# A change to a kernel

A Trainium2 kernel in raw Bass. Each change is traced through the code before it is run; then its result is given, and at the end why.

## The inputs

From the reference program:

~~~python
kernel_name = 'mk_decoder_preln_d4_seqx_r8_3357f6'
~~~

The reference program's inputs, by name, type and shape:

~~~text
x: float32 [8, 128, 128]
ctx_1024: float32 [8, 128, 128]
mask_BxSxS2_bf0: bool [8, 128, 128]
L0_attn_Wq: float32 [128, 1024]
L0_attn_Wkv: float32 [128, 64]
L0_attn_null_kv: float32 [64]
L0_attn_Wout: float32 [1024, 128]
L0_xattn_Wk: float32 [128, 128]
L0_xattn_bk: float32 [128]
L0_xattn_Wq: float32 [128, 128]
L0_xattn_bq: float32 [128]
L0_xattn_Wv: float32 [128, 128]
L0_xattn_bv: float32 [128]
L0_xattn_W1: float32 [128, 512]
L0_xattn_b1: float32 [512]
L0_xattn_W2: float32 [512, 128]
L0_xattn_b2: float32 [128]
L0_ffn_w_gate: float32 [512, 128]
L0_ffn_w_up: float32 [512, 128]
L0_ffn_w_down: float32 [128, 512]
L1_attn_in_proj_w: float32 [644, 128]
L1_attn_conv_w: float32 [384, 4]
L1_attn_conv_b: float32 [384]
L1_attn_init_states: float32 [4, 64, 64]
L1_attn_dt_bias: float32 [4]
L1_attn_A_log: float32 [4]
L1_attn_D: float32 [4]
L1_attn_norm_w: float32 [256]
L1_attn_out_proj_w: float32 [128, 256]
L1_xattn_wq_w: float32 [128, 128]
L1_xattn_wq_b: float32 [128]
L1_xattn_wk_w: float32 [128, 128]
L1_xattn_wk_b: float32 [128]
L1_xattn_wv_w: float32 [128, 128]
L1_xattn_wv_b: float32 [128]
L1_xattn_wo_w: float32 [128, 128]
L1_xattn_wo_b: float32 [128]
L1_ffn_router_scale: float32 [128]
L1_ffn_router_w: float32 [128, 8]
L1_ffn_gating_w: float32 [8, 2, 256, 128]
L1_ffn_linear_w: float32 [8, 256, 128]
L1_ffn_per_expert_scale: float32 [8]
L2_attn_Wq: float32 [128, 768]
L2_attn_Wk: float32 [128, 768]
L2_attn_Wv: float32 [128, 1536]
L2_attn_Wg: float32 [128, 1536]
L2_attn_Wo: float32 [1536, 128]
L2_attn_conv_q: float32 [768, 4]
L2_attn_conv_k: float32 [768, 4]
L2_attn_conv_v: float32 [1536, 4]
L2_attn_Wgk: float32 [128, 12]
L2_attn_Wb: float32 [128, 12]
L2_attn_b_b: float32 [12]
L2_attn_A_log: float32 [12]
L2_attn_dt_bias: float32 [12]
L2_attn_g_norm_weight: float32 [128]
L2_xattn_w_q: float32 [128, 128]
L2_xattn_b_q: float32 [128]
L2_xattn_w_k: float32 [128, 128]
L2_xattn_b_k: float32 [128]
L2_xattn_w_v: float32 [128, 128]
L2_xattn_b_v: float32 [128]
L2_xattn_w_o: float32 [128, 128]
L2_xattn_b_o: float32 [128]
L2_ffn_router_w: float32 [64, 128]
L2_ffn_correction_bias: float32 [64]
L2_ffn_up_w: float32 [64, 128, 64]
L2_ffn_down_w: float32 [64, 64, 128]
L2_ffn_shared_up_w: float32 [128, 256]
L2_ffn_shared_down_w: float32 [256, 128]
L3_attn_w_r: float32 [128, 128]
L3_attn_w_k: float32 [128, 128]
L3_attn_w_v: float32 [128, 128]
L3_attn_w_g: float32 [128, 128]
L3_attn_w_o: float32 [128, 128]
L3_attn_time_maa_k: float32 [128]
L3_attn_time_maa_v: float32 [128]
L3_attn_time_maa_r: float32 [128]
L3_attn_time_maa_g: float32 [128]
L3_attn_time_decay: float32 [16]
L3_attn_time_faaaa: float32 [16]
L3_attn_ln_g: float32 [128]
L3_attn_ln_b: float32 [128]
L3_xattn_Wq: float32 [128, 128]
L3_xattn_Wk: float32 [128, 128]
L3_xattn_Wv: float32 [128, 128]
L3_xattn_Wo: float32 [128, 128]
L3_ffn_W1: float32 [8, 128, 512]
L3_ffn_b1: float32 [8, 512]
L3_ffn_W2: float32 [8, 512, 128]
L3_ffn_b2: float32 [8, 128]
L3_ffn_Wr: float32 [128, 8]
L3_ffn_br: float32 [8]
~~~

## The kernel

This version passes the check below. Parts that the changes do not touch are left out, as marked.

~~~python
import numpy as np
import concourse.bass as bass
from concourse import mybir
F32 = mybir.dt.float32
BF16 = mybir.dt.bfloat16
U8 = mybir.dt.uint8
ALU = mybir.AluOpType
ACT = mybir.ActivationFunctionType
X = mybir.AxisListType.X
B, T, D = 8, 128, 128
H, HD = 16, 8
TOK = B * T
HALF = 512
# ... lines 14 to 21 left out
def pipeline(engine, step, per, lag, units=None):
# ... lines 23 to 43 left out
    def sb(self, name, shape, dtype=F32):
        return self.nc.alloc_sbuf_tensor(f"{self.name}_{name}", shape, dtype)
# ... lines 46 to 51 left out
        at, rows, cols = self.places[name]
# ... lines 53 to 55 left out
def bc(ap, axis, n):
    a = ap.unsqueeze(axis)
    shape = list(a.shape)
    shape[axis] = n
    return a.to_broadcast(shape)
def rows_of(ap, n):
    return ap.rearrange("p (a b) -> p a b", a=n)
# ... lines 63 to 91 left out
def begin(nc, g, loads):
    with nc.Block() as block:
# ... lines 94 to 99 left out
            def _(dve):
                dve.wait_ge(g.const.loaded, 16)
                nc.vector.tensor_copy(g.ident_bf[:], g.ident)
                for i in range(4):
                    part = slice(32 * i, 32 * i + 32)
                    nc.vector.tensor_copy(g.corner_bf[part, :], g.ident[part, part])
# ... lines 106 to 111 stand in the diff
class Norm:
    def __init__(self, nc, g, st, ahead=False, name="norm_"):
        self.nc, self.g = nc, g
        name = "ahead_" if ahead else name
        (self.var_ready, self.rstd_ready, self.h_ready, self.turned, self.hT_kept) = (
            st.sem(name + s) for s in ("var_ready", "rstd_ready", "h_ready", "turned", "hT_kept"))
# ... lines 118 to 126 left out
    def take_moments(self, dve, half, eps=1e-5):
# ... lines 128 to 136 left out
        b = slice(4 * half, 4 * half + 4)
        nc.vector.tensor_scalar(self.var[:, b], self.moments[:, b, 1], eps, None, ALU.add).then_inc(self.var_ready, 1)
    def invert(self, pool, half):
        if half < self.rooted:
            return
        b = slice(4 * half, 4 * half + 4)
        pool.wait_ge(self.var_ready, half + 1 - self.rooted)
        self.nc.gpsimd.tensor_tensor(self.rstd[:, b], self.var[:, b], self.power[:, b], ALU.pow).then_inc(self.rstd_ready, 1)
    def scale(self, dve, half):
# ... lines 146 to 150 left out
        for n in range(4 * half, 4 * half + 4):
            nc.vector.tensor_scalar(g.h[:, n, :], g.x[:, n, :], self.moments[:, n, 0:1], self.rstd[:, n:n + 1],
                                    ALU.subtract, ALU.mult).then_inc(self.h_ready, 1)
    def turn(self, pe, half, bank):
        if half < self.kept:
            return
        for j in range(4):
            if half >= self.scaled:
                pe.wait_ge(self.h_ready, 4 * (half - self.scaled) + j + 1)
            last = self.nc.tensor.transpose(bank[:, j * T:(j + 1) * T], self.g.h[:, 4 * half + j, :], self.g.ident)
        last.then_inc(self.turned, 1)
    def await_turned(self, engine, half):
        if half >= self.kept:
            engine.wait_ge(self.turned, half + 1 - self.kept)
    def keep(self, act, half, bank):
# ... lines 166 to 168 left out
        self.nc.scalar.activation(self.g.hT[:, half * HALF:(half + 1) * HALF], bank[:], ACT.Copy).then_inc(self.hT_kept, 1)
# ... lines 170 to 172 left out
def multi_query_attention(nc, g, w, st):
    NH, DH, Q = 16, 64, 4
    UNITS = B * NH // Q
    SCALE = DH ** -0.5
    W = T + 2
    norm, ahead = Norm(nc, g, st), Norm(nc, g, st, ahead=True)
    qT, kvT, kv = st.sb("qT", [128, NH // 2, TOK]), st.sb("kvT", [128, B, W]), st.sb("kv", [T, B, DH])
    causal, null_wide = st.sb("causal", [T, W], BF16), st.sb("null_wide", [128, T])
    top, shift, sums, inv = (st.sb(s, [T, 4, Q]) for s in ("top", "shift", "sums", "inv"))
    p, pT, oT = st.sb("p", [T, 4, Q, W]), st.sb("pT", [T, 3, Q * T]), st.sb("oT", [128, 4, 2 * T])
    (made, kept_act, kept_dve, null_ready, null_done, scored, shifted, exped, inverted, normed, turned, pT_kept_act,
     pT_kept_dve, mixed, oT_kept, projected, added) = (
        st.sem(s) for s in ("made", "kept_act", "kept_dve", "null_ready", "null_done", "scored", "shifted", "exped",
                            "inverted", "normed", "turned", "pT_kept_act", "pT_kept_dve", "mixed", "oT_kept",
                            "projected", "added"))
    bank = g.bank
# ... lines 189 to 208 left out
    def queries(i):
        j, half = (Q0.index(i), 0) if i in Q0 else (Q1.index(i), 1)
        return qT[:, j, half * HALF:(half + 1) * HALF]
# ... lines 212 to 216 left out
    with nc.Block() as block:
# ... lines 218 to 240 left out
        def _(pe):
            def make(i, lhsT, half):
                if i >= 4:
                    await_kept(pe, i - 4)
                nc.tensor.matmul(part(i)[:], lhsT, g.hT[:, half * HALF:(half + 1) * HALF], start=True, stop=True).then_inc(made, 1)
# ... lines 246 to 255 left out
            def scores(s):
# ... lines 257 to 267 left out
                if s >= 3:
                    pe.wait_ge(exped, s - 2)
                for a in range(2):
                    nc.tensor.matmul(bank[k + a][:, 0:2 * W], g.ident_bf[:], bc(causal[:], 1, 2), start=True, stop=False,
                                     skip_group_check=True)
                for j in range(2):
                    for a in range(2):
                        last = nc.tensor.matmul(bank[k + a][:, j * W:(j + 1) * W],
                                                qT[64 * a:64 * a + 64, 2 * q + j, n * T:(n + 1) * T],
                                                kvT[64 * a:64 * a + 64, n, :], start=False, stop=True,
                                                skip_group_check=True)
                last.then_inc(scored, 1)
            def turn(m):
# ... lines 281 to 285 left out
                last.then_inc(turned, 1)
            def mix(m):
# ... lines 288 to 295 left out
                last.then_inc(mixed, 1)
            def project(h):
                if h in LAST_OUT:
                    pe.wait_ge(oT_kept, 2 * h + 2)
                    pe.wait_ge(exped, (30, 32, 32)[h - 13])
# ... lines 301 to 336 left out
            def turn_context(half):
                if half == 0:
                    pe.wait_ge(g.ctx_loaded, 16)
                    pe.wait_ge(exped, 31)
# ... lines 341 to 343 left out
            for s in range(2, UNITS + 6):
# ... lines 345 to 352 left out
                if s == 32:
                    pe.wait_ge(exped, 30)
# ... lines 355 to 364 left out
        def _(act):
            def keep_hT(half):
                act.wait_ge(norm.turned, half + 1)
                nc.scalar.activation(g.hT[:, half * HALF:(half + 1) * HALF], part(3 * half)[:], ACT.Copy).then_inc(kept_act, 1)
# ... lines 369 to 371 left out
            def weigh(s):
                act.wait_ge(shifted, s + 1)
                if s >= 4:
                    act.wait_ge(turned, s - 3)
                k = 2 * (s % 3)
                for a in range(2):
                    for j in range(2):
                        i = 2 * a + j
                        last = nc.scalar.activation(p[:, s % 4, i, 0:T + 1], bank[k + a][:, j * W:j * W + T + 1], ACT.Exp,
                                                    bias=shift[:, s % 4, i:i + 1], scale=SCALE,
                                                    accum_out=sums[:, s % 4, i:i + 1])
                last.then_inc(exped, 1)
            def keep_turned(m):
                act.wait_ge(turned, m + 1)
                if m >= 3:
                    act.wait_ge(mixed, m - 2)
# ... lines 388 to 407 left out
            for half in range(2):
                act.wait_ge(ctx_turned, half + 1)
                nc.scalar.activation(g.ctxT[:, half * HALF:(half + 1) * HALF], bank[half][:], ACT.Copy)
        @block.vector
        def _(dve):
            def keep_keys(i, half):
                dve.wait_ge(made, MADE.index(i) + 1)
                nc.vector.tensor_copy(keys(half), rows_of(part(i)[:], 4)).then_inc(kept_dve, 1)
# ... lines 416 to 418 left out
            def keep_values(i, half):
                dve.wait_ge(made, MADE.index(i) + 1)
                nc.vector.tensor_tensor(kv[:, 4 * half:4 * half + 4, :], rows_of(part(i)[:, 0:4 * DH], 4),
                                        bc(w["null_row"][:, 0:DH], 1, 4), ALU.subtract).then_inc(kept_dve, 1)
            def find_shift(s):
                dve.wait_ge(scored, s + 1)
                nc.vector.tensor_reduce(top[:, s % 4, :].rearrange("p (a j) -> p a j", a=2), both_banks(s), X, ALU.max)
                dve.drain()
                nc.vector.tensor_scalar(shift[:, s % 4, :], top[:, s % 4, :], -SCALE, None, ALU.mult).then_inc(shifted, 1)
            def invert(m):
                dve.wait_ge(exped, m + 1)
                nc.vector.reciprocal(inv[:, m % 4, :], sums[:, m % 4, :]).then_inc(inverted, 1)
            def keep_turned(m):
                dve.wait_ge(turned, m + 1)
                if m >= 3:
                    dve.wait_ge(mixed, m - 2)
                nc.vector.tensor_copy(pT[:, m % 3, :], tps[:]).then_inc(pT_kept_dve, 1)
            def keep_mixed(m):
                dve.wait_ge(mixed, m + 1)
# ... lines 438 to 467 left out
            for s in range(2, UNITS + 6):
# ... lines 469 to 481 left out
                if s == 29:
                    dve.wait_ge(norm.turned, 2)
                    ahead.scale(dve, 0)
    g.norm_scaled, g.norm_kept = 1, 1
def small_head_attention(nc, g, w, st, scale, keys_from, shared_mask=None, per_sequence=False, out_weight=None):
    LAST = B + 4
    G = 4
    split = Norm.is_kept(g)
    FIRST = HALF // 2 if split else HALF
    carries = out_weight is not None
# ... lines 492 to 510 stand in the diff
    k_bank_too = bank[3]
    masked = per_sequence or shared_mask is not None
    if per_sequence:
        places = st.sb("places", [128, 4, T], BF16)
    elif masked:
# ... lines 516 to 518 left out
    mix, o_bank, top_bank = bank[0], bank[1][:, 0:T], bank[3][:, 0:T]
    turned_bank, out_bank = bank[4], bank[5][:, 0:D]
    hT_bank, q_bank, k_bank, v_bank = (bank[0], bank[4]), (bank[2], bank[7]), (bank[1], bank[6]), (bank[7], bank[5])
    keys_here = keys_from is g.hT
    last_bias = "bo" in w.places and out_weight is not None
    def half_of(t, half):
        return t[:, half * HALF:(half + 1) * HALF]
    with nc.Block() as block:
# ... lines 527 to 530 left out
        def _(pool):
            def scale_mask(n):
                nc.gpsimd.tensor_scalar(g.mask_parts[:, n, :, :], g.mask8[:, n, :, :], NEG, None, ALU.mult).then_inc(mask_ready, 1)
            if per_sequence:
                nc.gpsimd.memset(places[:], 0.0)
                pool.drain()
                for m in range(4):
# ... lines 538 to 547 stand in the diff
                scale_mask(0)
                scale_mask(1)
            for b in range(4):
                nc.gpsimd.memset(values[:, b, :, :], 0.0)
            pool.drain()
            nc.gpsimd.memset(counters[:, 0:32, :], 1.0).then_inc(cleared, 1)
            for b in range(4, B):
                nc.gpsimd.memset(values[:, b, :, :], 0.0)
            pool.drain()
            nc.gpsimd.memset(counters[:, 32:64, :], 1.0).then_inc(cleared, 1)
            if per_sequence:
# ... lines 559 to 566 stand in the diff
            if per_sequence:
                for n in range(5, B):
                    scale_mask(n)
            if carries:
                ahead.invert(pool, 0)
        @block.tensor
        def _(pe):
            def make_first_keys():
                nc.tensor.matmul(k_bank[0][:, 0:FIRST], w["wk"], keys_from[:, 0:FIRST], start=True, stop=True).then_inc(k_made, 1)
                if split:
                    nc.tensor.matmul(k_bank_too[:, 0:HALF - FIRST], w["wk"], keys_from[:, FIRST:HALF],
                                     start=True, stop=True).then_inc(k_made_too, 1)
            def make_more_keys():
                nc.tensor.matmul(k_bank[1][:], w["wk"], half_of(keys_from, 1), start=True, stop=True).then_inc(k_made, 1)
            def make_values(half):
                nc.tensor.matmul(v_bank[half][:], g.ident, bc(w["bv"], 1, 4), start=True, stop=False, skip_group_check=True)
                for j in range(4):
                    b = 4 * half + j
                    last = nc.tensor.matmul(v_bank[half][:, j * D:(j + 1) * D], g.ctxT[:, b * T:(b + 1) * T], w["wv"],
                                            start=False, stop=True, skip_group_check=True)
                last.then_inc(v_made, 1)
            def make_queries(half):
                norm.await_kept(pe, half)
                if half == 1:
                    pe.wait_ge(v_kept, 1)
                nc.tensor.matmul(q_bank[half][:], w["wq"], half_of(g.hT, half), start=True, stop=True).then_inc(q_made, 1)
            def turn_shared_mask():
                nc.tensor.matmul(mask_banks[0][:, 0:T], shared_mask, g.ident_bf[:], start=True, stop=True).then_inc(mask_made, 1)
                pe.wait_ge(copies_ready, 1)
# ... lines 596 to 598 left out
                last.then_inc(mask_made, 1)
            def repeat_turned_mask():
                pe.wait_ge(mask_kept, 1)
                for m in range(4):
                    last = nc.tensor.matmul(mask_banks[2][:, m * T:(m + 1) * T], copies[:, m, :, :].rearrange("p i q -> p (i q)"),
                                            mask_turned[:], start=True, stop=True)
                last.then_inc(mask_made, 1)
# ... lines 606 to 619 stand in the diff
                    pe.wait_ge(oT_kept, n - 3)
                if per_sequence:
                    if n == 0:
                        pe.wait_ge(places_ready, 1)
                    pe.wait_ge(mask_ready, n + 1)
                    for m in range(4):
                        for i in range(G):
                            rows = slice(32 * i, 32 * i + 32)
                            nc.tensor.matmul(score[i][:], places[rows, m, :], bc(g.mask_parts[rows, n, m, :], 1, 4),
                                             start=(m == 0), stop=False, skip_group_check=True)
                elif masked:
                    if n == 0:
                        pe.wait_ge(mask_kept, 3)
                    for m in range(4):
                        for i in range(G):
                            rows = slice(32 * i, 32 * i + 32)
                            nc.tensor.matmul(rows_of(score[i][:], 4)[:, :, 32 * m:32 * m + 32], by_key[rows, m, :],
# ... lines 637 to 650 stand in the diff
                if n >= 2:
                    pe.wait_ge(normed, n - 1)
                if n >= 4 and out_weight is not None:
                    pe.wait_ge(added, n - 3)
                if masked:
                    for m in range(4):
                        for i in range(G):
                            rows = slice(32 * i, 32 * i + 32)
                            part = g.mask_parts[rows, n, m, :] if per_sequence else by_query[rows, m, :]
                            nc.tensor.matmul(rows_of(flip[i][:], 4)[:, :, 32 * m:32 * m + 32], part,
                                             bc(g.corner_bf[rows, :], 1, 4), start=(m == 0), stop=False, skip_group_check=True)
                for r in range(4):
# ... lines 663 to 677 stand in the diff
                    pe.wait_ge(topped, G * (n + 2) + 1)
                for R in range(2):
                    for s in range(2):
                        for j in range(4):
                            h = 8 * R + 2 * j + s
                            last = nc.tensor.matmul(mix[32 * j:32 * j + 32, R * T:(R + 1) * T], values[:, n, h, :],
                                                    pT[:, n % 2, h, :], start=(s == 0), stop=(s == 1))
                last.then_inc(mixed, 1)
            def turn_out(n):
                pe.wait_ge(normed, n + 1)
                if n + 3 < B:
                    pe.wait_ge(topped, G * (n + 3) + 2)
                if n >= 1:
                    pe.wait_ge(oT_kept, n)
                nc.tensor.transpose(o_bank, o[:].rearrange("p m s d -> p (m s d)"), g.ident).then_inc(o_turned, 1)
            def turn_top(n):
                pe.wait_ge(topped, G * (n + 1))
                nc.tensor.transpose(top_bank, top[:], g.ident).then_inc(top_turned, 1)
            def project(n):
                pe.wait_ge(oT_kept, n + 1)
                if n + 3 < B:
                    pe.wait_ge(exped, G * (n + 3) + 2)
# ... lines 700 to 702 left out
            def turn_mixed(n):
                pe.wait_ge(raw_kept, n + 1)
                if n + 1 < B:
                    pe.wait_ge(exped, G * (n + 1) + 1)
                if n >= 1:
                    pe.wait_ge(normed, n)
                for R in range(2):
                    last = nc.tensor.transpose(turned_bank[:, R * T:(R + 1) * T], raw[:, R, :], g.ident)
                last.then_inc(turned, 1)
# ... lines 712 to 728 left out
            if shared_mask is not None:
                pe.wait_ge(mask_kept, 3)
# ... lines 731 to 740 left out
            for k in range(1, LAST):
# ... lines 742 to 753 left out
                if carries and k == B + 1:
                    ahead.turn(pe, 0, score[2])
# ... lines 756 to 758 left out
        def _(act):
            def keep_keys():
                act.wait_ge(shift_ready, 1)
                act.wait_ge(k_made, 1)
                for r in range(4):
                    nc.scalar.activation(ks[:, r, 0:FIRST], k_bank[0][:, 0:FIRST], ACT.Identity, bias=shift[:, r:r + 1],
# ... lines 765 to 771 stand in the diff
            def keep_values(half):
                act.wait_ge(cleared, half + 1)
                act.wait_ge(v_made, half + 1)
                nc.scalar.activation(slots[:, 32 * half:32 * half + 32], v_bank[half][:].rearrange("p (m s d) -> p m s d", s=2, d=HD),
                                     ACT.Copy).then_inc(v_kept, 1)
            def weigh(n, banks):
                if n >= 2:
                    act.wait_ge(mixed, n - 1)
                for i in banks:
                    act.wait_ge(flipped, G * n + i + 1)
                    nc.scalar.activation(pT[:, n % 2, 4 * i:4 * i + 4, :], rows_of(flip[i][:], 4), ACT.Exp,
                                         scale=scale).then_inc(exped, 1)
# ... lines 784 to 786 left out
            def keep_raw(n):
                act.wait_ge(mixed, n + 1)
                nc.scalar.activation(raw[:], rows_of(mix[:, 0:2 * T], 2), ACT.Copy).then_inc(raw_kept, 1)
# ... lines 790 to 806 left out
            for k in range(1, LAST):
# ... lines 808 to 815 left out
                if carries and k == B + 2:
                    ahead.keep(act, 0, score[2])
        @block.vector
        def _(dve):
            def keep_shared_mask():
                nc.vector.tensor_copy(copies[:], bc(g.ident_bf[:].rearrange("p (m q) -> p m q", m=4), 2, 4)).then_inc(copies_ready, 1)
                for m, (out, cols) in enumerate(((mask_turned[:], T), (by_query[:].rearrange("p m k -> p (m k)"), HALF),
                                                 (by_key[:].rearrange("p m k -> p (m k)"), HALF))):
                    dve.wait_ge(mask_made, m + 1)
                    nc.vector.tensor_copy(out, mask_banks[m][:, 0:cols]).then_inc(mask_kept, 1)
            def keep_keys():
                dve.wait_ge(shift_ready, 1)
                dve.wait_ge(k_made_too, 1)
                for r in range(4):
                    nc.vector.tensor_scalar(ks[:, r, FIRST:HALF], k_bank_too[:, 0:HALF - FIRST], g.in_group[:, r:r + 1], shift[:, r:r + 1],
                                            ALU.mult, ALU.add).then_inc(k_kept_by_dve, 1)
            def find_top(n):
                if n >= 1:
# ... lines 834 to 844 stand in the diff
                nc.vector.reciprocal(inv[:], heads[:, :, 2 * HD:2 * HD + 2])
                dve.drain()
                nc.vector.tensor_tensor(o[:], heads[:, :, 0:2 * HD].rearrange("p m (s d) -> p m s d", s=2),
                                        bc(inv[:], 3, HD), ALU.mult).then_inc(normed, 1)
            def add(n):
                if n == 0 and last_bias:
                    dve.wait_ge(biased, 1)
                dve.wait_ge(projected, n + 1)
                nc.vector.tensor_tensor(g.x[:, n, :], g.x[:, n, :], out_bank, ALU.add).then_inc(added, 1)
            if shared_mask is not None:
                keep_shared_mask()
            if split:
                keep_keys()
            norm.take_moments(dve, 0)
# ... lines 859 to 864 stand in the diff
                    dve.drain()
                    ahead.take_moments(dve, 0)
                if carries and k == 9:
                    norm.await_turned(dve, 1)
                    ahead.scale(dve, 0)
# ... lines 870 to 875 stand in the diff
                    normalise(k - 2)
    if carries:
        g.norm_scaled, g.norm_kept = 1, 1
    return oT, ks
def cross_attention(nc, g, w, st):
    small_head_attention(nc, g, w, st, HD ** -0.5, g.ctxT, out_weight=w["wo"])
def masked_cross_attention(nc, g, w, st):
    small_head_attention(nc, g, w, st, HD ** -0.5, g.ctxT, per_sequence=True, out_weight=w["wo"])
def attention_with_mlp(nc, g, w, st):
    NJ = 4
    bank = g.bank
# ... lines 887 to 889 left out
    ternary, rows = TernaryWeights(nc, g, st), QuantisedRows(nc, g, st)
    with nc.Block() as block:
# ... lines 892 to 895 left out
        def _(pe):
            def raise_to(m):
# ... lines 898 to 900 left out
                nc.tensor.matmul(bank[m % 6][:], w["w1"][:, j * 128:(j + 1) * 128],
                                 oT[:, half * HALF:(half + 1) * HALF], start=True, stop=True).then_inc(up, 1)
# ... lines 903 to 924 left out
        def _(act):
            for m in range(2 * NJ):
                j, half = m % NJ, m // NJ
                act.wait_ge(up, m + 1)
                nc.scalar.activation(hid[:, j, half * HALF:(half + 1) * HALF], bank[m % 6][:], ACT.Gelu,
                                     bias=w["b1"][:, j:j + 1]).then_inc(kept, 1)
        @block.vector
        def _(dve):
            def add(half):
                b = slice(4 * half, 4 * half + 4)
                dve.wait_ge(down, half + 1)
                nc.vector.tensor_tensor(g.x[:, b, :], g.x[:, b, :], rows_of(bank[6 + half][:], 4), ALU.add)
# ... lines 937 to 951 left out
class TernaryWeights:
    def __init__(self, nc, g, st):
        self.nc, self.g, self.w = nc, g, g.packs["L0_ffn"]
        self.rowsum, self.unit_inv = st.sb("rowsum", [128, 3]), st.sb("unit_inv", [128, 3])
        self.wf = st.sb("wf", [128, 3, HALF])
        self.summed, self.means, self.unit_ready = (st.sem(s) for s in ("rows_summed", "means", "unit_ready"))
    def sum_rows(self, dve):
        nc, w, rowsum = self.nc, self.w, self.rowsum
        dve.wait_ge(w.loaded, 16)
        for j, name in enumerate(("gate", "up", "down")):
            nc.vector.tensor_reduce(rowsum[:, j:j + 1], w[name], X, ALU.add, apply_absolute_value=True)
        dve.drain()
        nc.vector.tensor_scalar(rowsum[:], rowsum[:], 1.0 / (HALF * D), None, ALU.mult).then_inc(self.summed, 1)
# ... lines 965 to 967 left out
    def round_weights(self, dve, bank):
# ... lines 969 to 977 left out
        nc.vector.tensor_scalar(wf[:], wf[:], ROUND, ROUND, ALU.add, ALU.subtract)
# ... lines 979 to 1007 left out
class SoftmaxRouter:
    E = 8
    def __init__(self, nc, g, w, st):
        self.nc, self.g, self.w = nc, g, w
        E = self.E
# ... lines 1013 to 1015 left out
        self.made, self.centered, self.exped, self.routed, self.combine_turned, self.combT_kept, self.biases = (
            st.sem(s) for s in ("made", "centered", "exped", "routed", "combine_turned", "combT_kept", "biases"))
# ... lines 1018 to 1039 left out
    def scalar(self, act):
        act.wait_ge(self.centered, 1)
        self.nc.scalar.activation(self.logit[:], self.logit[:], ACT.Exp).then_inc(self.exped, 1)
    def keep_weights(self, act):
        act.wait_ge(self.combine_turned, 1)
        for half in range(2):
# ... lines 1046 to 1048 left out
    def vector(self, dve):
# ... lines 1050 to 1059 left out
        nc.vector.tensor_tensor(logit[:], logit[:], best[:, :, 0:1].to_broadcast([T, B, E]),
                                ALU.subtract).then_inc(self.centered, 1)
        dve.wait_ge(self.exped, 1)
# ... lines 1063 to 1071 left out
        for half in range(2):
            b = slice(4 * half, 4 * half + 4)
            self.nc.vector.tensor_tensor(self.g.x[:, b, :], self.g.x[:, b, :], rows_of(self.g.bank[6 + half][:], 4), ALU.add)
class RenormedRouter:
    E = 8
    def __init__(self, nc, g, w, st):
        self.nc, self.g, self.w = nc, g, w
        E = self.E
# ... lines 1080 to 1084 left out
        self.power_set, self.squared, self.rms_ready, self.router_ready, self.made, self.centered, self.exped = (
            st.sem(s) for s in ("power_set", "squared", "rms_ready", "router_ready", "made", "centered", "exped"))
# ... lines 1087 to 1099 left out
    def scalar(self, act):
        act.wait_ge(self.centered, 1)
        self.nc.scalar.activation(self.logit[:], self.logit[:], ACT.Exp).then_inc(self.exped, 1)
# ... lines 1103 to 1113 left out
    def vector(self, dve):
# ... lines 1115 to 1125 left out
        nc.vector.tensor_tensor(logit[:], logit[:], best[:, :, 0:1].to_broadcast([T, B, E]),
                                ALU.subtract).then_inc(self.centered, 1)
        dve.wait_ge(self.exped, 1)
# ... lines 1129 to 1141 left out
class GroupedRouter:
    E, G, SCALE = 64, 8, 2.5
    def __init__(self, nc, g, w, st):
        self.nc, self.g, self.w = nc, g, w
        E, G = self.E, self.G
        self.combine = st.sb("combine", [T, B, E])
        self.score, self.biased, self.chosen, self.rest = (st.sb(s, [T, B, E]) for s in ("score", "biased", "chosen", "rest"))
# ... lines 1149 to 1169 left out
    def score_groups(self, dve, half):
        nc, G = self.nc, self.G
        score, biased, chosen, rest = (self.of(t, half) for t in (self.score, self.biased, self.chosen, self.rest))
# ... lines 1173 to 1188 left out
        nc, G = self.nc, self.G
# ... lines 1190 to 1205 left out
    def choose_experts(self, dve, half):
        nc = self.nc
        biased, rest, best = (self.of(t, half) for t in (self.biased, self.rest, self.best))
# ... lines 1209 to 1214 left out
    def weigh_experts(self, dve, half):
        nc = self.nc
        score, chosen, rest, combine = (self.of(t, half) for t in (self.score, self.chosen, self.rest, self.combine))
# ... lines 1218 to 1231 left out
def many_experts(nc, g, w, st):
    SHARED, TILES, AHEAD, BATCH, RING = 2, 32, 20, 4, 3
# ... lines 1234 to 1236 left out
    bank = g.bank
# ... lines 1238 to 1243 left out
        st.sem(s) for s in ("hidden", "relued", "squared", "weighed", "summed", "y_kept", "y_turned", "share_turned",
                            "share_kept", "share_written"))
# ... lines 1246 to 1248 left out
        half, j = k // PER_HALF, k % PER_HALF
        return half, j < SHARED, (TILES + j if j < SHARED else j - SHARED)
    def weighed_before(k):
        half, j = k // PER_HALF, k % PER_HALF
# ... lines 1253 to 1400 left out
def gated_experts(nc, g, w, st):
    E, TILES = 8, 2
    norm, route = Norm(nc, g, st), RenormedRouter(nc, g, w, st)
    bank = g.bank
# ... lines 1405 to 1498 left out
def wide_experts(nc, g, w, st):
    E, TILES = 8, 4
    norm, route = Norm(nc, g, st), SoftmaxRouter(nc, g, w, st)
    bank = g.bank
    rows, shift = g.bias_rows, st.sb("shift", [128, E * TILES])
    aT = st.sb("aT", [128, 2, TILES, HALF])
    rows_turned, shift_kept, hidden, activated, summed, added = (
        st.sem(s) for s in ("rows_turned", "shift_kept", "hidden", "activated", "summed", "added"))
# ... lines 1507 to 1510 left out
    with nc.Block() as block:
# ... lines 1512 to 1516 left out
        def _(pe):
# ... lines 1518 to 1538 left out
            nc.tensor.transpose(bank[6][:, 0:E * TILES], rows, g.ident[0:E * TILES, 0:E * TILES]).then_inc(rows_turned, 1)
# ... lines 1540 to 1554 left out
        def _(act):
            act.wait_ge(rows_turned, 1)
            nc.scalar.activation(shift[:], bank[6][:, 0:E * TILES], ACT.Copy).then_inc(shift_kept, 1)
# ... lines 1558 to 1560 left out
            for m in range(UNITS):
# ... lines 1562 to 1566 left out
                for j in range(TILES):
                    act.wait_ge(hidden, TILES * m + j + 1)
                    nc.scalar.activation(aT[:, u, j, :], up[j][:], ACT.Gelu,
                                         bias=shift[:, TILES * ex + j:TILES * ex + j + 1]).then_inc(activated, 1)
# ... lines 1571 to 1594 left out
def ternary_ffn(nc, g, w, st):
    INNER, PAIRS = HALF, B // 2
    bank, wq, unit = g.bank, g.ternary_wq, g.ternary_unit
    norm, ahead = Norm(nc, g, st), Norm(nc, g, st, ahead=True)
    rows = QuantisedRows(nc, g, st)
# ... lines 1600 to 1605 left out
        st.sem(s) for s in ("h_turned", "hqT_kept", "hidden", "silu_ready", "prod_ready", "inverted", "scaled",
                            "rounded", "prod_turned", "prodT_kept", "made", "added"))
    gate, up, tps, out = bank[0:2], bank[2:4], g.bank_bf[4:6], bank[6:8]
    with nc.Block() as block:
# ... lines 1610 to 1665 left out
        def _(act):
            def keep_rows(half):
                act.wait_ge(h_turned, half + 1)
                nc.scalar.activation(hqT[:, half * HALF:(half + 1) * HALF], tps[half][:, 0:HALF], ACT.Copy).then_inc(hqT_kept, 1)
# ... lines 1670 to 1684 left out
            def keep_products(q):
                for u in range(2):
# ... lines 1687 to 1689 left out
                    nc.scalar.activation(prodT[:, u, :, :], rows_of(tps[u][:, 0:HALF], 4), ACT.Copy).then_inc(prodT_kept, 1)
# ... lines 1691 to 1701 left out
        def _(dve):
# ... lines 1703 to 1718 left out
            def round_products(q):
# ... lines 1720 to 1722 left out
                nc.vector.tensor_scalar(prodq[:], prodf[:], ROUND, ROUND, ALU.add, ALU.subtract).then_inc(rounded, 1)
# ... lines 1724 to 1753 left out
def time_mix(nc, g, w, st):
    bank = g.bank
# ... lines 1756 to 1759 left out
    own, earlier = st.sb("own", [D, 4, D]), st.sb("earlier", [D, 4, D])
    kT, gateT = st.sb("kT", [D, TOK]), st.sb("gateT", [D, TOK])
# ... lines 1762 to 1777 left out
    R, K, V, G = range(4)
    turn_bank, r_bank, k_bank, v_bank, g_bank = bank[0:2], (bank[2], bank[7]), (bank[3], bank[6]), (bank[4], bank[7]), bank[6:8]
    score, y_bank, c_bank, small_bank, last_bank = bank[0:4], bank[4], bank[5], bank[6], (bank[7], *bank[0:3])
# ... lines 1781 to 2128 left out
def state_space(nc, g, w, st):
    norm, ahead = Norm(nc, g, st), Norm(nc, g, st, ahead=True)
    NH, DH, DS, TAPS = 4, 64, 64, 4
    DI = NH * DH
    UNITS = 8
    bank = g.bank
    rows = (128, 128, DS, DS)
# ... lines 2136 to 2153 left out
    mixed, seg, ysum, yps, out = bank[0:2], bank[2:4], bank[4:6], bank[6], bank[7]
# ... lines 2155 to 2163 left out
    with nc.Block() as block:
# ... lines 2165 to 2197 left out
        def _(pe):
# ... lines 2199 to 2231 left out
            def sum_pairs(n):
# ... lines 2233 to 2241 left out
                for j in range(2):
                    nc.tensor.matmul(ysum[u][:, DI + j * 128:DI + (j + 1) * 128], c[:, j, n, :], skip[:, j, :], start=True, stop=False,
                                     skip_group_check=True)
# ... lines 2245 to 2294 left out
        def _(act):
# ... lines 2296 to 2300 left out
            def silu(m):
                j, b = unit(m)
                act.wait_ge(convolved, m + 1)
                nc.scalar.activation(c[0:rows[j], j, b, :], c[0:rows[j], j, b, :], ACT.Silu,
                                     bias=w["conv_b"][0:rows[j], j:j + 1]).then_inc(silu_done, 1)
# ... lines 2306 to 2440 left out
def delta_rule(nc, g, w, st):
    norm, ahead = Norm(nc, g, st), Norm(nc, g, st, ahead=True)
    NH, DK, DV, TAPS, G, NB = 12, 64, 128, 4, 4, 32
# ... lines 2444 to 2446 left out
    bank, banks = g.bank, g.banks
    TILES = [M for M in range(8 * GROUPS) if M < 8 or M % 8 < 4]
# ... lines 2449 to 2541 left out
    with nc.Block() as block:
# ... lines 2543 to 2598 left out
                last = nc.gpsimd.tensor_copy(pick[:, i, 2 * i:2 * i + 2], g.const["half"])
# ... lines 2600 to 2875 left out
        def _(act):
# ... lines 2877 to 2951 left out
            def keep_carry(k):
# ... lines 2953 to 2956 left out
                nc.scalar.activation(carried[64:128, k % 2, :, :], rows_of(bank_carry[64:128, 0:256], G), ACT.Copy).then_inc(carry_kept, 1)
            def keep_far(k):
                act.wait_ge(far_made, k + 1)
                nc.scalar.activation(AT[0:64, k % B, :, 64:128], rows_of(bank_carry[0:64, 0:256], G), ACT.Copy).then_inc(far_kept, 1)
# ... lines 2961 to 3047 left out
        def _(dve):
# ... lines 3049 to 3158 left out
            def keep_low(hg, half):
                dve.wait_ge(low_made, 2 * hg + half + 1)
                after(dve, carry_made, B * hg)
                nc.vector.tensor_copy(half_inverse[BLOCKS[1], 4 * half:4 * half + 4, :, 0:NB].rearrange("p b h s -> p (b h) s"),
                                      rows_of(bank_join[half][BLOCKS[1], :], 16)).then_inc(low_kept, 1)
# ... lines 3164 to 3287 left out
def build(nc, dram, out, layouts, first=0, last=12):
    g = Net()
    g.dram = dram
    g.banks = nc.alloc_psum_tensor("banks", [128, 8, HALF], F32)
    g.bank = [g.banks[:, n, :] for n in range(8)]
    g.bank_bf = [t[:].bitcast(BF16) for t in g.bank]
    sb = nc.alloc_sbuf_tensor
    g.x, g.h = sb("x", [T, B, D], F32), sb("h", [T, B, D], F32)
    g.hT, g.ctxT = sb("hT", [D, TOK], F32), sb("ctxT", [D, TOK], F32)
# ... lines 3297 to 3302 stand in the diff
        sb(f"norm_{n}", [T, B], F32) for n in ("var", "rstd", "power")]
    x_loaded, stored = nc.alloc_semaphore("x_loaded"), nc.alloc_semaphore("stored")
    g.x_loaded = x_loaded
    g.norm_rooted, g.norm_scaled, g.norm_kept = 0, 0, 0
    g.ternary_wq, g.ternary_unit = sb("ternary_wq", [128, 3, HALF], BF16), sb("ternary_unit", [128, 3], F32)
    g.region_a = sb("region_a", [128, max(layouts[n][1] for n in ("L1_ffn", "L2_ffn"))], F32)
# ... lines 3309 to 3342 left out
    g.ident = g.const["ident"]
# ... lines 3344 to 3364 left out
def constants():
    r, c = np.arange(128)[:, None], np.arange(128)[None, :]
    f = np.float32
    return [
        ("ident", np.eye(128, dtype=f)),
        ("head", (r // HD == np.arange(H)[None, :]).astype(f)),
# ... lines 3371 to 3396 left out
def every_row(v, rows=128):
# ... lines 3398 to 3405 left out
def attention_pieces(weights, biases=None):
# ... lines 3407 to 3410 left out
    bq, bk, bv, bo = biases
    return pieces + [("bq", column(bq)), ("bk", column(bk)), ("bv", every_row(bv)), ("bo", every_row(bo))]
def state_space_pieces(i):
    w_in, conv_w, conv_b = i["L1_attn_in_proj_w"], i["L1_attn_conv_w"], i["L1_attn_conv_b"]
    parts = ((0, 128), (128, 256), (256, 320), (320, 384))
    taps, shift = np.zeros((128, 4, 4), np.float32), np.zeros((128, 4), np.float32)
# ... lines 3417 to 3490 left out
~~~

## The check

Each version is built for the chip and then run in the instruction-level simulator with its race detector on. The run must end, and the outputs must be finite and agree with the reference within bounds. A version can fail by a data race, a semaphore race, a deadlock, NaN or inf, wrong values, a read of memory that it has not written, or a refusal by the build. The simulator fills memory that was never written with NaN and refuses most reads of bytes that still belong to an earlier tile. The race detector takes semaphore waits and drains, with what follows from them, as order. Queue order serves between TensorE's matmuls and transposes, except in the row-tile case below; on another engine it does not order a compute instruction's write after an earlier compute instruction's read, whatever the distance. It also counts as data races, when nothing orders them, two engines on one PSUM bank and 32-partition quadrant, reads included; two matmuls from different row tiles of one tiling mode into one bank and quadrant; and two Pool instructions in which different Q7 cores both read or both write the same 16 partitions, the cores being counted from each operand's start partition. A wait on an engine's compute instruction covers its earlier compute instructions. Most reads of SBUF or PSUM bytes last written under another tensor's name are refused, padding included.

## Change 1, to the kernel above

~~~diff
--- before.py
+++ after.py
@@ -106,6 +106,9 @@
                 nc.vector.tensor_copy(g.causal_bf[:, 0, :], g.const["neg_causal"])
                 nc.vector.tensor_copy(g.shifted_bf[:, 0, :], g.const["neg_shifted"])
                 nc.vector.tensor_reduce(g.in_group[:], g.const["head"].rearrange("p (i r) -> p r i", r=4), X, ALU.add)
+                nc.vector.tensor_reduce(g.top_row[:], g.ident.rearrange("p (i c) -> p c i", c=32)[:, 24:28, :], X, ALU.add)
+                dve.drain()
+                nc.vector.tensor_reduce(g.not_last[:], g.in_group[:, 0:3], X, ALU.add)
             @block.gpsimd
             def _(pool):
                 nc.gpsimd.memset(g.norm_scratch[4][:], -0.5)
@@ -492,19 +495,19 @@
     norm = Norm(nc, g, st)
     ahead = Norm(nc, g, st, ahead=True) if carries else None
     ks, values = st.sb("ks", [128, 4, TOK]), st.sb("values", [T, B, H, 4 * HD])
-    shift, kT, minus = st.sb("shift", [128, 4]), st.sb("kT", [128, HALF]), st.sb("minus", [128, 4, T])
+    shift, kT, minus = st.sb("shift", [128, 4]), st.sb("kT", [128, HALF]), st.sb("minus", [128, T])
     slots = values[:].rearrange("p b (j s) (t d) -> p (b j) (s t) d", s=2, d=HD)[:, :, 0::5, :]
     counters = values[:].rearrange("p b (j s) d -> p (b j) (s d)", s=2)[:, :, 2 * HD::4 * HD + 1]
     qT, oT = st.sb("qT", [128, TOK]), st.sb("oT", [128, TOK])
-    top, topT = st.sb("top", [T, 128]), st.sb("topT", [128, T])
+    top, q_first, q_top = st.sb("top", [T, 128]), st.sb("q_first", [128, TOK]), st.sb("q_top", [128, T])
     pT, raw = st.sb("pT", [T, 2, H, T]), st.sb("raw", [128, 2, T])
     inv, o = st.sb("inv", [T, H // 2, 2]), st.sb("o", [T, H // 2, 2, HD])
-    (cleared, shift_ready, minus_ready, places_ready, mask_ready, copies_ready, mask_made, mask_kept, q_made, q_kept, k_made, k_made_too, k_kept, k_kept_by_dve, k_kept_too,
-     kT_kept, v_made, v_kept, biased, scored, topped, top_turned, topT_kept, flipped, exped, mixed, raw_kept, turned,
+    (cleared, shift_ready, minus_ready, places_ready, mask_ready, copies_ready, mask_made, mask_kept, q_made, q_kept, q_first_kept, k_made, k_made_too, k_kept, k_kept_by_dve, k_kept_too,
+     kT_kept, v_made, v_kept, biased, scored, topped, top_turned, q_topped, flipped, exped, mixed, raw_kept, turned,
      normed, o_turned, oT_kept, projected, added) = (
         st.sem(s) for s in ("cleared", "shift_ready", "minus_ready", "places_ready", "mask_ready", "copies_ready", "mask_made", "mask_kept", "q_made",
-                            "q_kept", "k_made", "k_made_too", "k_kept", "k_kept_by_dve", "k_kept_too", "kT_kept", "v_made", "v_kept", "biased", "scored",
-                            "topped", "top_turned", "topT_kept", "flipped", "exped", "mixed", "raw_kept", "turned",
+                            "q_kept", "q_first_kept", "k_made", "k_made_too", "k_kept", "k_kept_by_dve", "k_kept_too", "kT_kept", "v_made", "v_kept", "biased", "scored",
+                            "topped", "top_turned", "q_topped", "flipped", "exped", "mixed", "raw_kept", "turned",
                             "normed", "o_turned", "oT_kept", "projected", "added"))
     bank = g.bank
     score, flip = bank[0:4], bank[4:8]
@@ -538,10 +541,12 @@
                     last = nc.gpsimd.tensor_copy(places[:, m, 32 * m:32 * m + 32], g.corner_bf[:])
                 last.then_inc(places_ready, 1)
             pool.wait_ge(w.loaded, 16)
-            nc.gpsimd.tensor_tensor(shift[:], g.in_group[:], w["bk"].to_broadcast([128, 4]), ALU.mult).then_inc(shift_ready, 1)
+            nc.gpsimd.tensor_tensor(shift[:], g.in_group[:], w["bk"].to_broadcast([128, 4]), ALU.mult)
+            pool.drain()
+            nc.gpsimd.tensor_tensor(shift[:, 0:3], shift[:, 0:3], g.top_row[:, 0:3], ALU.subtract).then_inc(shift_ready, 1)
             norm.invert(pool, 0)
             nc.gpsimd.memset(top[:], 0.0)
-            nc.gpsimd.tensor_scalar(minus[:], bc(g.in_group[:], 2, T), -1.0, None, ALU.mult).then_inc(minus_ready, 1)
+            nc.gpsimd.tensor_scalar(minus[:], g.top_row[:, 3:4].to_broadcast([128, T]), -1.0, None, ALU.mult).then_inc(minus_ready, 1)
             norm.invert(pool, 1)
             if per_sequence:
                 pool.wait_ge(g.mask_loaded, 64)
@@ -559,8 +564,9 @@
                 for n in range(2, 5):
                     scale_mask(n)
             pool.wait_ge(kT_kept, 1)
-            nc.gpsimd.tensor_tensor(ks[:, :, HALF:TOK], bc(kT[:], 1, 4), bc(g.in_group[:], 2, HALF),
-                                    ALU.mult).then_inc(k_kept_too, 1)
+            for r in range(4):
+                nc.gpsimd.tensor_scalar(ks[:, r, HALF:TOK], kT[:], g.in_group[:, r:r + 1], shift[:, r:r + 1],
+                                        ALU.mult, ALU.add).then_inc(k_kept_too, 1)
             if last_bias:
                 pool.wait_ge(norm.h_ready, 4 * (2 - norm.scaled))
                 nc.gpsimd.tensor_tensor(g.x[:], g.x[:], bc(w["bo"], 1, B), ALU.add).then_inc(biased, 1)
@@ -606,14 +612,14 @@
             def scores(n):
                 if n == 0:
                     pe.wait_ge(q_kept, 1)
+                    pe.wait_ge(q_first_kept, 1)
                     pe.wait_ge(k_kept, 4)
                 if n == 0 and split:
                     pe.wait_ge(k_kept_by_dve, 4)
                 if n == 4:
-                    pe.wait_ge(q_kept, 2)
-                    pe.wait_ge(k_kept_too, 1)
+                    pe.wait_ge(k_kept_too, 4)
                 if n >= 1:
-                    pe.wait_ge(topT_kept, n)
+                    pe.wait_ge(q_topped, n)
                 if n >= 3:
                     pe.wait_ge(raw_kept, n - 2)
                 if n >= 4:
@@ -637,14 +643,19 @@
                                              bc(g.corner_bf[rows, :], 1, 4), start=(m == 0), stop=False, skip_group_check=True)
                 for i in range(G):
                     rows = slice(32 * i, 32 * i + 32)
-                    nc.tensor.matmul(score[i][:], qT[rows, n * T:(n + 1) * T], ks[rows, :, n * T:(n + 1) * T],
-                                     start=not masked, stop=True, skip_group_check=True).then_inc(scored, 1)
+                    nc.tensor.matmul(score[i][:, 0:3 * T], q_first[rows, n * T:(n + 1) * T], ks[rows, 0:3, n * T:(n + 1) * T],
+                                     start=not masked, stop=False, skip_group_check=True)
+                for i in range(G):
+                    rows = slice(32 * i, 32 * i + 32)
+                    nc.tensor.matmul(score[i][:, 3 * T:4 * T], qT[rows, n * T:(n + 1) * T], ks[rows, 3, n * T:(n + 1) * T],
+                                     start=False, stop=True, skip_group_check=True).then_inc(scored, 1)
             def flip_scores(n):
-                pe.wait_ge(topT_kept, n + 1)
+                pe.wait_ge(q_topped, n + 1)
                 if n == 0:
                     pe.wait_ge(v_kept, 2)
                     pe.wait_ge(kT_kept, 1)
                     pe.wait_ge(q_kept, 2)
+                    pe.wait_ge(q_first_kept, 2)
                     pe.wait_ge(minus_ready, 1)
                 if n >= 1:
                     pe.wait_ge(exped, G * n)
@@ -663,15 +674,12 @@
                     for i in range(G):
                         rows = slice(32 * i, 32 * i + 32)
                         nc.tensor.matmul(flip[i][:, r * T:(r + 1) * T], ks[rows, r, n * T:(n + 1) * T],
-                                         qT[rows, n * T:(n + 1) * T], start=(not masked and r == 0), stop=False,
-                                         skip_group_check=True)
-                for r in range(4):
-                    for i in range(G):
-                        rows = slice(32 * i, 32 * i + 32)
-                        last = nc.tensor.matmul(flip[i][:, r * T:(r + 1) * T], minus[rows, r, :], topT[rows, :],
-                                                start=False, stop=True, skip_group_check=True)
-                        if r == 3:
-                            last.then_inc(flipped, 1)
+                                         q_top[rows, :] if r < 3 else qT[rows, n * T:(n + 1) * T],
+                                         start=(not masked and r == 0), stop=False, skip_group_check=True)
+                for i in range(G):
+                    rows = slice(32 * i, 32 * i + 32)
+                    nc.tensor.matmul(flip[i][:, 3 * T:4 * T], minus[rows, :], q_top[rows, :],
+                                     start=False, stop=True, skip_group_check=True).then_inc(flipped, 1)
             def mix_values(n):
                 pe.wait_ge(exped, G * (n + 1))
                 if n + 2 < B:
@@ -765,7 +773,7 @@
                                          scale=g.in_group[:, r:r + 1]).then_inc(k_kept, 1)
             def keep_more_keys():
                 act.wait_ge(k_made, 2)
-                nc.scalar.activation(kT[:], k_bank[1][:], ACT.Identity, bias=w["bk"]).then_inc(kT_kept, 1)
+                nc.scalar.activation(kT[:], k_bank[1][:], ACT.Copy).then_inc(kT_kept, 1)
             def keep_queries(half):
                 act.wait_ge(q_made, half + 1)
                 nc.scalar.activation(half_of(qT, half), q_bank[half][:], ACT.Identity, bias=w["bq"]).then_inc(q_kept, 1)
@@ -834,11 +842,16 @@
                     dve.wait_ge(top_turned, n)
                 for i in range(G):
                     dve.wait_ge(scored, G * n + i + 1)
-                    nc.vector.tensor_reduce(top[:, 32 * i:32 * i + 32:HD], rows_of(score[i][:], 4), X,
+                    nc.vector.tensor_reduce(top[:, 32 * i + 24:32 * i + 28], rows_of(score[i][:], 4), X,
                                             ALU.max).then_inc(topped, 1)
             def keep_top(n):
                 dve.wait_ge(top_turned, n + 1)
-                nc.vector.tensor_copy(topT[:], top_bank).then_inc(topT_kept, 1)
+                dve.wait_ge(q_first_kept, n // 4 + 1)
+                nc.vector.tensor_tensor(q_top[:], q_first[:, n * T:(n + 1) * T], top_bank, ALU.add).then_inc(q_topped, 1)
+            def keep_first_queries(half):
+                dve.wait_ge(q_kept, half + 1)
+                nc.vector.tensor_scalar(half_of(q_first, half), half_of(qT, half), g.not_last[:], None,
+                                        ALU.mult).then_inc(q_first_kept, 1)
             def normalise(n):
                 dve.wait_ge(turned, n + 1)
                 heads = rows_of(turned_bank[:, 0:2 * T], H // 2)
@@ -859,6 +872,7 @@
             norm.take_moments(dve, 1)
             norm.scale(dve, 0)
             norm.scale(dve, 1)
+            keep_first_queries(0)
             dve.wait_ge(minus_ready, 1)
             for k in range(LAST):
                 if carries and k == 8:
@@ -870,6 +884,8 @@
                 if k < B:
                     find_top(k)
                     keep_top(k)
+                if k == 0:
+                    keep_first_queries(1)
                 if 0 <= k - 4 < B and out_weight is not None:
                     add(k - 4)
                 if 0 <= k - 2 < B:
@@ -3297,6 +3313,7 @@
     g.ident_bf = sb("ident_bf", [T, T], BF16)
     g.causal_bf, g.shifted_bf = sb("causal_bf", [T, 1, T], BF16), sb("shifted_bf", [T, 1, T], BF16)
     g.in_group, g.corner_bf = sb("in_group", [128, 4], F32), sb("corner_bf", [128, 32], BF16)
+    g.top_row, g.not_last = sb("top_row", [128, 4], F32), sb("not_last", [128, 1], F32)
     g.ctx_loaded = nc.alloc_semaphore("ctx_loaded")
     g.mask_loaded, g.bias_loaded = nc.alloc_semaphore("mask_loaded"), nc.alloc_semaphore("bias_loaded")
     g.norm_scratch = [sb("norm_stats", [T, B, 6], F32), sb("norm_moments", [T, B, 2], F32)] + [
~~~

### Trace

1. The hunks in order.
- `begin`: two new VectorE reduces, `g.top_row` [128,4] from `g.ident` and `g.not_last` [128,1] from `g.in_group`, with a drain between.
- Allocations: `minus` shrinks to [128,T]; `topT` goes; `q_first` [128,TOK] and `q_top` [128,T] come; semaphores `q_first_kept`, `q_topped`.
- Pool: `shift[:, 0:3]` loses `top_row`; `minus` comes from `top_row[:, 3:4]`.
- Pool: the second half of `ks` is four instructions, `k_kept_too` counts to 4.
- `scores`: waits change; `q_kept >= 2` at n == 4 goes; one matmul per bank becomes two.
- `flip_scores`: new waits; `q_top` is the moving operand for r < 3; one `minus` matmul per bank.
- `keep_more_keys`: a plain copy without the bias.
- VectorE: `top` columns move to 32i+24..27; `keep_top` writes `q_top`; new `keep_first_queries`.
- `build`: two small tensors.

2. The constants. `in_group[p, r]` sums `head[p, 4i+r]` over i, so it is 1 where (p // 8) % 4 == r. `top_row[p, j]` sums `ident[p, 32i + 24 + j]` over i, so it is 1 where p % 32 == 24 + j. `not_last` is 1 where p % 32 < 24. The second reduce reads `in_group`, written two instructions earlier; `dve.drain()` stands between them. Both tensors are written under their own names in `begin`'s block, and the readers are in a later block.

3. Scores for r < 3. `ks[:, r]` is (k + bk) on rows of group r and -1 on row 24+r of each 32, since `shift` = in_group·bk − top_row and in_group[24+r, r] = 0. `q_first` is 0 on rows 24..31, so the -1 rows add nothing: q·(k+bk) results. For r = 3, `shift[:, 3]` is untouched and `qT` is used whole against rows 24..31. Second half: `kT` is now unbiased, and kT·in_group + shift adds the bias once.

4. Flipped scores. `top[q, 32i+24+r]` is the maximum of head 4i+r; the transpose puts it on partition 32i+24+r. Other columns hold 0 from `memset(top[:], 0.0)`, covered by `dve.wait_ge(minus_ready, 1)`. So `q_top` = q on rows 0..23, the maxima on rows 24..27, 0 on 28..31. For r < 3: k·q − max_r. For r = 3: k·q from `qT`, then `minus` (−1 on row 27, all columns) times `q_top` gives −max_3. The arithmetic matches the old form.

5. PSUM flags. Unmasked: the first matmul on `score[i]` has start=True and writes columns 0..383. The Trainium skill, "PSUM — Partial Sum Buffer", states that such a matmul clears the bits of the whole bank on the quadrants written, and that a later one without the flag overwrites where bits are clear. Columns 384..511 are thus overwritten by the r = 3 matmul. Masked: the mask matmuls have set the bits everywhere and both add. In `flip[i]`, r = 3 writes 384..511 and the `minus` matmul adds to it. Bank i is written by row tile i in each of these matmuls, so no two row tiles meet in a bank. `scored` and `flipped` still count 4 per n, on the last write to each bank.

6. The removed wait `q_kept >= 2` at n == 4. `scores(4)` reads the second halves of `qT` and `q_first`. It waits `q_topped >= 4`, from `keep_top(3)`, a VectorE instruction after `keep_first_queries(1)`, which waited `q_kept >= 2`. A wait on an engine's compute instruction covers its earlier compute instructions, so both reads are ordered.

7. `q_top` reuse. `keep_top(n)` overwrites what `flip_scores(n-1)` reads. It waits `top_turned >= n+1`. The TensorE loop (lines 742 to 753) is left out, so the place of `turn_top(n)` relative to `flip_scores(n-1)` is not shown; the writer, its wait and the reading function are those of `topT`. Its read of `q_first` is covered by `q_first_kept >= n // 4 + 1`: 1 for n = 0..3, 2 for n = 4..7. It has one PSUM input only, which is legal.

8. Deadlock? `keep_first_queries(0)` waits `q_kept >= 1`, and `norm.scale` is issued before it. `keep_first_queries(1)` follows `keep_top(0)` and needs `q_kept >= 2`; `flip_scores(0)` already needed that value, and the place of `make_queries(1)` is in lines left out. The printed lines form no cycle.

9. Pool neighbours in the `ks` loop. Each of four instructions writes its own `ks[:, r, HALF:TOK]`, all from partition 0, so core k keeps partitions 16k..16k+15. `kT` is covered by `kT_kept >= 1`. Both pointer scalars are fp32.

10. The new read of `shift` on Pool. The loop reads `shift[:, r:r + 1]`, written for r < 3 by the Pool subtraction that increments `shift_ready` and for r = 3 by the Pool multiplication before it. Does anything order them? `pool.drain()` after the `values` memsets comes between, twice, and drains count as order. The in-place subtraction itself follows its own new drain. ScalarE and VectorE readers wait `shift_ready >= 1`, now on the later instruction. VectorE's `keep_keys` and the Pool loop only read `shift`.

11. `minus` reads `top_row[:, 3:4]` broadcast along the free axis, starting at partition 0, as the output does. TensorE waits `minus_ready >= 1` at n == 0.

12. Banks against the removed instructions. The removed matmuls carried only the `flipped` increment, which moved. `keep_first_queries` touches SBUF only. It reads `qT` after `q_kept`, and in these lines nothing writes that half again. `find_top(n)` writes `top` after `top_turned >= n`. `keep_top` reads `bank[3]` after `top_turned`, and `scores(n+1)` waits `q_topped >= n+1` before writing `score[3]`. `mix_values` and `turn_out` wait on `topped`, whose count is unchanged.

13. Space per partition per call: `q_first` +4096, `q_top` +512, `topT` −512, `minus` 2048 → 512 gives −1536: net +2560 bytes. `Stage.sb` calls `alloc_sbuf_tensor`; at least three calls exist (cross, masked, MLP), about 7.5 KiB or more if nothing is freed, plus the two small tensors. The total cannot be formed from the printed lines.

14. Semaphores: `topT_kept` becomes `q_topped`, and `q_first_kept` is one more per call. `k_kept_too` is waited at its final value 4 only; `q_first_kept` has a single incrementing engine. How `st.sem` allocates is left out, so the count cannot be formed.

15. Weighing. The arithmetic closes in steps 3 and 4, the flags in step 5, the order in steps 6 and 10. Left open are the SBUF and semaphore totals and the TensorE loop order. The riskiest new access is the Pool read of `shift` in the `ks` loop, closed by `pool.drain()`; next is the second half of `q_first` in `scores(4)`, closed by `pe.wait_ge(q_topped, n)`. The forecast is a pass, with a refusal for space as the main alternative.

Verdict before the run: it passes the check (chance of passing: 77 in 100).

### Result

The version passed the check. It also gave the right result on a Trainium2 chip.

## Why change 1 passed

A near version failed with a data race:

~~~text
PsumBankConflict: PSUM bank conflict (core 0): DVE READ(banks) and the earlier Activation READ(banks) both use PSUM bank 2, partitions 0-31, and nothing orders them: the earlier instruction is Activation instruction #158 and engine DVE is only synchronized with Activation instructions through #157.
Prior Instruction I-2496 : ACT Activation wait:S[L0_xattn_q_made]>=1 out=[dt.float32@L0_xattn_qT_set:[[1024, 128], [1, 512]]] in=[dt.float32@banks_set+1024:[[4096, 128], [1, 512]], dt.float32@region_b_set+3651:[[12432, 128], [1, 1]], 1, 0] func=ActivationFunctionType.Identity  update:S[L0_xattn_q_kept]++1
[cut]
~~~

From that version to this one:

~~~diff
--- before.py
+++ after.py
@@ -850,7 +850,7 @@
                 nc.vector.tensor_tensor(q_top[:], q_first[:, n * T:(n + 1) * T], top_bank, ALU.add).then_inc(q_topped, 1)
             def keep_first_queries(half):
-                dve.wait_ge(q_made, half + 1)
-                nc.vector.tensor_scalar(half_of(q_first, half), q_bank[half][:], w["bq"], g.not_last[:],
-                                        ALU.add, ALU.mult).then_inc(q_first_kept, 1)
+                dve.wait_ge(q_kept, half + 1)
+                nc.vector.tensor_scalar(half_of(q_first, half), half_of(qT, half), g.not_last[:], None,
+                                        ALU.mult).then_inc(q_first_kept, 1)
             def normalise(n):
                 dve.wait_ge(turned, n + 1)
~~~

The fold could most easily have broken where the new `q_first` is made. `keep_first_queries` reads `half_of(qT, half)` from SBUF after `dve.wait_ge(q_kept, half + 1)`, so VectorE does not read the queries in `q_bank[half]`, and ScalarE's `keep_queries` reads them there alone. (`find_top` does read bank 2 later, as `score[2]`, after `scored`.)

The near version waited on `q_made` and read `q_bank[half][:]` itself. `keep_queries` waits on the same `q_made`, so both engines were released by one matmul with no order between them. The message names the earlier instruction: I-2496, the activation that writes `L0_xattn_qT` and increments `q_kept`; its input offset 1024 is 2 × 512, bank 2, which is `q_bank[0]`. The printed part does not name the VectorE instruction; it is likely that `tensor_scalar`, the only instruction besides the wait that differs.

The deciding rule is the check's: two engines on one PSUM bank and quadrant race, reads included. The Trainium skill, "PSUM — Partial Sum Buffer", agrees: a ScalarE read with a VectorE read raises a collision error, and colliding readers mostly get wrong data. The near version on a chip: not run.

The same `q_kept` wait also replaces the removed `pe.wait_ge(q_kept, 2)` in `scores`, through `pe.wait_ge(q_topped, n)`. The arithmetic holds because `not_last` zeroes rows 24 to 31 of each 32, where the maxima and the −1 entries sit.

The trace in hindsight. Steps 6 and 12 decided it: step 12 noted that `keep_first_queries` touches SBUF only and reads `qT` after `q_kept`, the line that the near version lacked, though step 15 did not rank it among the risks. Steps 7, 8, 13 and 14 rested on left-out lines: the TensorE loop order, the place of `make_queries(1)`, the SBUF total and semaphore allocation; step 2's placing of the readers in a later block was also unprinted. The pass settles these for the check: the build found room, the run ended, and no race was reported on `q_top` reuse.

To carry over. When a change adds a second product derived from a matmul result, check whether the new instruction reads the PSUM bank on another engine than the existing reader, and whether a wait orders the two readers; a shared wait on the matmul does not.
